# A change to a kernel

A Trainium2 kernel in raw Bass. Each change is traced through the code before it is run; then its result is given, and at the end why.

## The inputs

From the reference program:

~~~python
kernel_name = 'mk_perceiver_d2_seqx_r4_71cb23'
~~~

The reference program's inputs, by name, type and shape:

~~~text
x: float32 [2, 256, 256]
ctx_512: float32 [2, 4096, 128]
L0_xattn_Wq: float32 [256, 256]
L0_xattn_Wkv: float32 [512, 128]
L0_xattn_Wo: float32 [256, 256]
L0_attn_conv_w: float32 [256, 1, 4]
L0_attn_conv_b: float32 [256]
L0_attn_A: float32 [256, 16]
L0_attn_Bp_w: float32 [16, 256]
L0_attn_Bp_b: float32 [16]
L0_attn_Cp_w: float32 [16, 256]
L0_attn_Cp_b: float32 [16]
L0_attn_D: float32 [256]
L0_attn_gate_w: float32 [256, 256]
L0_attn_gate_b: float32 [256]
L0_attn_out_w: float32 [256, 256]
L0_attn_out_b: float32 [256]
L0_attn_ln_g: float32 [256]
L0_attn_ln_b: float32 [256]
L0_ffn_w_freq_real: float32 [256, 256]
L0_ffn_w_freq_imag: float32 [256, 256]
L0_ffn_bias: float32 [256]
L1_xattn_Wq: float32 [256, 256]
L1_xattn_bq: float32 [256]
L1_xattn_Wk: float32 [128, 256]
L1_xattn_bk: float32 [256]
L1_xattn_Wv: float32 [128, 256]
L1_xattn_bv: float32 [256]
L1_attn_wq: float32 [256, 256]
L1_attn_bq: float32 [256]
L1_attn_wk: float32 [256, 256]
L1_attn_bk: float32 [256]
L1_attn_wv: float32 [256, 256]
L1_attn_bv: float32 [256]
L1_attn_wo: float32 [256, 256]
L1_attn_bo: float32 [256]
L1_ffn_W1: float32 [8, 1024, 256]
L1_ffn_W2: float32 [8, 256, 1024]
L1_ffn_Wr: float32 [8, 256]
~~~

## The kernel

This version passes the check below. Parts that the changes do not touch are left out, as marked.

~~~python
from contextlib import ExitStack
import numpy as np
import concourse.bass as bass
from concourse import mybir
F32 = mybir.dt.float32
F32R = mybir.dt.float32r
U32 = mybir.dt.uint32
ALU = mybir.AluOpType
ACT = mybir.ActivationFunctionType
AX = mybir.AxisListType
P = 128
B, L, D = 2, 256, 256
T = B * L
NT = T // P
QT = L // P
KF = D // P
S, LAT = 4096, 128
H, DH = 16, 16
SCALE = DH ** -0.5
EPS = 1e-5
NST, TAPS = 16, 4
E, F = 8, 1024
FT = F // P
TOPU = 5
HU = H * TOPU
GH = 4
NG = B * H // GH
KT = S // P
CK = 1024
NC = S // CK
PK = 512
NPC = B * S // PK
RB = 3 * DH
RS = 2 * RB
VW = GH * (DH + 1)
UNITS = 32
MAX_STEPS = 27
TURN_STEP = 29
PRING = 4
ARENA = 11936
TURNS = {0: 1, 1: 2, 3: 3, 4: 4, 5: 5, 6: 6}
KST, VST = 16 * 2, 16
LOADQ, LOADK = 16 * 6, 16 * 3
VECS = ("L0_attn_conv_b", "L0_attn_D", "L0_attn_gate_b", "L1_xattn_bq", "L1_xattn_bk", "L1_attn_bq", "L1_attn_bk")
PACK = (("L0_attn_gate_w", D), ("L0_attn_out_w", D), ("L0_attn_Bp_w", NST), ("L0_attn_Cp_w", NST), ("L0_attn_Bp_w", NST),
        ("L0_attn_Cp_w", NST), ("L1_xattn_Wq", D), ("L1_xattn_Wk", LAT), ("L1_attn_wq", D), ("L1_attn_wk", D),
        ("L1_attn_wv", D), ("L1_attn_wo", D), ("L1_ffn_Wr", E), ("L0_attn_conv_w", TAPS), ("L0_attn_A", NST))
AS_IS = ("L1_xattn_Wq", "L0_attn_conv_w", "L0_attn_A")
ROWS = ("L0_attn_out_b", "L0_attn_ln_g", "L0_attn_ln_b", "L0_ffn_bias", "L1_xattn_bv", "L1_attn_bv", "L1_attn_bo",
        "L1_attn_bq")
def perceiver(nc, a):
    ctx = ExitStack()
    with ctx:
        def sb(name, shape, dt=F32):
            return ctx.enter_context(nc.sbuf_tensor(name, shape, dt))
        def sem(name):
            return ctx.enter_context(nc.semaphore(name))
        ps = ctx.enter_context(nc.psum_tensor("ps", [P, 8, 512], F32))
        def f32(v):
            return v.bitcast(F32)
        k_stack = sb("k_stack", [P, 2, 2, S], F32R)
        qm_stack = sb("qm_stack", [P, 2, 2, 2 * L], F32R)
        qe_stack = sb("qe_stack", [P, 2, 2, 2 * L], F32R)
        k_hi = sb("k_hi", [P, 2, 2, PK], F32R)
        k_lo = sb("k_lo", [P, 2, 2, PK], F32R)
        xn_hi = sb("xn_hi", [P, KF, T], F32R)[:, :, :]
        xn_lo = sb("xn_lo", [P, KF, T], F32R)[:, :, :]
        nm_t = sb("nm", [P, 8], F32R)
        ident_r = sb("ident_r", [P, P], F32R)
        bc_hl = sb("bc_hl", [64, T], F32R)
        sel_n = sb("sel_n", [64, 2 * NST], F32R)
        nm4 = sb("nm4", [1, L], F32R)
        ones_r = sb("ones_r", [1, P], F32R)
        q_hi = k_stack[:, 1, 0, 0:2 * T].rearrange("p (c t) -> p c t", c=2)
        q_lo = k_stack[:, 1, 0, 2 * T:4 * T].rearrange("p (c t) -> p c t", c=2)
        ident = sb("ident", [P, P])
        X = sb("X", [P, NT, D])
        xn = sb("xn", [P, NT, D])
        xnT = sb("xnT", [P, KF, T])
        stats = sb("stats", [P, NT, 6])
        mv = sb("mv", [P, NT, 2])
        minus_half = sb("minus_half", [P, NT])
        rstd = sb("rstd", [P, NT])
        w_a = sb("w_a", [P, KF, D])
        w_kv = sb("w_kv", [P, 2 * D])
        w_o = sb("w_o", [P, NG // B, D])
        w_all = sb("w_all", [P, KF, sum(n for _, n in PACK)])
        col = [0]
        def packed(*names):
            n = sum(w for _, w in names)
            v = w_all[:, :, col[0]:col[0] + n]
            col[0] += n
            return v
        w_gate, w_out, bc_w, w_q1, w_k1 = (packed(*PACK[i:j]) for i, j in ((0, 1), (1, 2), (2, 6), (6, 7), (7, 8)))
        w5 = [packed(PACK[i]) for i in range(8, 12)]
        w_r, conv_w, a_log = (packed(PACK[i]) for i in range(12, 15))
        bc_b = sb("bc_b", [64, 1])
        vecs = sb("vecs", [P, len(VECS), KF])
        a_dec = sb("a_dec", [P, KF, NST])
# ... lines 100 to 107 left out
        def carve(*shape):
            n = int(np.prod(shape))
            v = arena[:, off[0]:off[0] + n]
            off[0] += n
            assert off[0] <= ARENA, off[0]
            names = "abcd"[:len(shape)]
            if len(shape) == 1:
                return v
            return v.rearrange("p (%s) -> p %s" % (" ".join(names), " ".join(names)),
                               **{c: s for c, s in zip(names[1:], shape[1:])})
        v_grp = carve(2, KT, VW)
        probs = carve(PRING, 512)
        o_raw = carve(NG + 1, L)
        cx = carve(2, PK)
        v_stage = carve(2, NG // B, PK // P, VW)
        mxp = carve(8, NC)
        k_full = o_raw[:, 0:NG, :].rearrange("p g l -> p (g l)").rearrange("p (r k f) -> p r k f", r=2, k=2)
        off[0] = 0
        dft = carve(5, KF, D)
        wf = carve(2, KF, D)
        uf = carve(2, KF, D)
        assert off[0] <= 2 * KT * VW + PRING * 512 + (NG + 1) * L
        off[0] = 2 * KT * VW + PRING * 512 + (NG + 1) * L
        o_sum = carve(2, L)
        o_n = carve(NG, L)
        head_ones_t = sb("head_ones", [P, P])
        head_ones = head_ones_t[:, :]
# ... lines 135 to 186 left out
        w1, w2 = (carve(KF, F), w1_1), (w2_0, w2_1)
        parts6 = k_stack[:, :, :, :].rearrange("p a b k -> p (a b k)")
        def part6(i, par, n):
            lo = (4 * par + i) * KF * F
            return parts6[:, lo:lo + KF * F].rearrange("p (a b) -> p a b", a=n)
        w1_hi, w1_lo = ([part6(i, par, KF) for par in range(2)] for i in (0, 1))
        w2_hi, w2_lo = ([part6(i, par, FT) for par in range(2)] for i in (2, 3))
        stage1 = [v[:, :, :, :].rearrange("p a b k -> p (a b) k") for v in (qm_stack, qe_stack, k_hi, k_lo)]
        h_hi = [stage1[ft // 4][:, ft % 4, :] for ft in range(FT)]
        h_lo = [stage1[2 + ft // 4][:, ft % 4, :] for ft in range(FT)]
# ... lines 197 to 214 left out
        def flat6(v):
            return v.rearrange("p a b -> p (a b)")
        umask3 = sb("umask3", [HU, H, TOPU])
        umask = sb("umask", [HU, 8])
# ... lines 219 to 221 left out
        qd = nc.dram_tensor("q_parts", [2, NG, GH * DH, L], F32, kind="Internal").ap()
        kd = nc.dram_tensor("k_parts", [2, NG, GH * DH, S], F32, kind="Internal").ap()
        vd = nc.dram_tensor("v_parts", [NG, P, KT, VW], F32, kind="Internal").ap()
        sems = {}
        def s(name):
            if name not in sems:
                sems[name] = ctx.enter_context(nc.semaphore(name))
            return sems[name]
        block = ctx.enter_context(nc.Block())
        def scaled_rows(v, n):
            return v.unsqueeze(1).to_broadcast([P, n, D])
        @block.sync
        def _(sp):
# ... lines 235 to 242 left out
            def store_parts(b, nb, n, par):
                sp.wait_ge(s("kl_done"), 2 * n + 2)
                for i, part in enumerate((k_hi, k_lo)):
                    sp.dma_start(kd[i, 4 * b:4 * b + 4, :, bass.ds(nb * PK, PK)].rearrange(
                        "(c g) r k -> (g r) c k", g=2), f32(part[:, par, :, :])).then_inc(s(f"k_out{par}"), 16)
                sp.wait_ge(s("v_done"), 2 * n + 2 + 2)
                sp.dma_start(vd[4 * b:4 * b + 4, :, bass.ds(nb * 4, 4), :].rearrange("g p k v -> p g k v"),
                             v_stage[:, par, :, :, :]).then_inc(s(f"v_out{par}"), 16)
            def load_q(buf, name, g, par):
                for ab in range(2):
                    for blk, hl in enumerate((0, 0, 1)):
                        r = blk * 2 * DH + ab * DH
                        src = qd[hl, bass.ds(g, 1)].rearrange("g (r a d) q -> d (g r) a q", a=2, d=DH)[:, :, ab, :]
                        sp.dma_start(f32(buf[r:r + DH, par, :, ab * L:(ab + 1) * L]), src).then_inc(s(f"{name}{par}"), 16)
            def load_k(g, par, c):
                for blk, hl in enumerate((0, 1, 0)):
                    src = kd[hl, bass.ds(g, 1), :, c * CK:(c + 1) * CK].rearrange("g (r d) k -> d (g r) k", d=2 * DH)
                    sp.dma_start(f32(k_stack[blk * 2 * DH:(blk + 1) * 2 * DH, par, :, c * CK:(c + 1) * CK]), src
                                 ).then_inc(s(f"ks_in{par}{c}"), 16)
            def load_v(g, par):
                sp.dma_start(v_grp[:, par, :, :], vd[bass.ds(g, 1)].rearrange("g p k v -> p (g k) v")
                             ).then_inc(s(f"vs_in{par}"), 16)
            def chunk_traffic(b, nb, par, last=False):
                n = b * NPC // B + nb
                if not last:
                    sp.wait_ge(s("kv_ready"), 4 * n + 4)
                    load_ctx(n + 2, par)
                store_parts(b, nb, n, par)
            for n in range(NPC):
# ... lines 272 to 280 left out
                elif n == 3:
                    sp.wait_ge(s("q_out"), 16 * 2 * B)
                    sp.wait_ge(s("q_zero"), 1)
                    load_q(qm_stack, "qm_in", 0, 0)
                if n in (3, 5, 7, 9):
# ... lines 286 to 289 left out
                elif n == 11:
                    for p2 in range(2):
                        sp.wait_ge(s(f"v_out{p2}"), VST * (NC + 1))
                    sp.wait_ge(s("dft_done"), 1)
                    sp.wait_ge(s("q_zero"), 2)
                    load_q(qe_stack, "qe_in", 0, 0)
                    load_v(0, 0)
                elif n == 12:
# ... lines 298 to 300 left out
            for c in range(2, NC):
                load_k(1, 1, c)
            load_q(qe_stack, "qe_in", 1, 1)
            load_v(1, 1)
            for par in range(2):
                sp.wait_ge(s(f"k_out{par}"), KST * (NPC // 2 + 1))
                sp.wait_ge(s(f"v_out{par}"), VST * (NPC // 2 + 1))
            with sp.Fori(0, NG // 2 - 1) as i:
                for par in range(2):
                    g = i * 2 + par
                    sp.wait_ge(s("mx_ready"), (g + 1) * UNITS)
                    load_q(qm_stack, "qm_in", g + 2, par)
                    for c in range(NC):
                        sp.wait_ge(s("s_ready"), 2 * KT * g + 2 * (KT // NC) * (c + 1))
                        load_k(g + 2, par, c)
                    load_q(qe_stack, "qe_in", g + 2, par)
                    sp.wait_ge(s("pv_done"), KT * (g + 1) + 2)
                    load_v(g + 2, par)
# ... lines 319 to 325 left out
            def load_w1(e, par):
                sp.dma_start(w1[par].unsqueeze(1), a["w1T"][bass.ds(e, 1)].rearrange("e (c p) f -> p e c f", p=P)
                             ).then_inc(s(f"w1_in{par}"), 16)
            def load_w2(e, par):
                sp.dma_start(w2[par].unsqueeze(1), a["w2T"][bass.ds(e, 1)].rearrange("e (c p) d -> p e c d", p=P)
                             ).then_inc(s(f"w2_in{par}"), 16)
# ... lines 332 to 350 left out
            def step(ins):
                steps[0] += 1
                ins.then_inc(s("pool_step"), 1)
                pool.wait_ge(s("pool_step"), steps[0])
            def rstd_of(k):
                pool.wait_ge(s("ln_var"), k + 1)
                pool.tensor_tensor(rstd[:, :], mv[:, :, 1], minus_half[:, :], ALU.pow).then_inc(s("ln_rstd"), 1)
            def onezero(view, conds, fill=0.0):
                step(pool.memset(view, 1.0))
                for op, base, pat, mul in conds:
                    step(pool.affine_select(out=view, in_=view, compare_op=op, fill=fill, base=base,
                                            pattern=pat, channel_multiplier=mul))
# ... lines 363 to 412 left out
            def w1_low(e, par):
                pool.wait_ge(s("w1_hi_ready"), e + 1)
                pool.tensor_tensor(flat6(w1_lo[par]), flat6(w1[par]), f32(flat6(w1_hi[par])), ALU.subtract
                                   ).then_inc(s("w1_split"), 1)
            def w2_low(e, par):
                pool.wait_ge(s("w2_hi_ready"), e + 1)
                pool.tensor_tensor(flat6(w2_lo[par]), flat6(w2[par]), f32(flat6(w2_hi[par])), ALU.subtract
                                   ).then_inc(s("w2_split"), 1)
# ... lines 421 to 436 left out
            w2_low(0, 0)
            w1_low(1, 1)
            w2_low(1, 1)
            with pool.Fori(1, E // 2) as i:
                for par in range(2):
                    w1_low(2 * i + par, par)
                    w2_low(2 * i + par, par)
        @block.scalar
        def _(act):
            act.sem_inc(s("v_done"), 2)
            act.sem_inc(s("k_copied"), 2)
            act.sem_inc(s("p_ready"), 2)
            act.sem_inc(s("o_evac"), 1)
            act.sem_inc(s("hs_ready"), 4)
            act.wait_ge(s("x_in"), 16)
            act.dma_start(wf[:, :, :, :], a["freqT"].rearrange("m (c p) n -> p m c n", p=P)).then_inc(s("dft_in"), 16)
            act.dma_start(dft[:, :, :, :], a["dft"].rearrange("m (c p) n -> p m c n", p=P)).then_inc(s("dft_in"), 16)
            def xnT_0(k):
                act.wait_ge(s("ln_tr"), TURNS[k])
                act.activation(xnT[:, 0, :], ps[:, 6, :], ACT.Copy).then_inc(s("lnT_a"), 1)
            def project_out(n, par, turn, more=True):
                act.wait_ge(s(f"k_out{par}"), KST * (turn + 1))
                for k in range(2):
                    act.wait_ge(s("kv_ready"), 4 * n + k + 1)
                    act.activation(k_hi[:, par, k, :], ps[:, 4 + k, :], ACT.Copy)
                    act.activation(k_full[:, par, k, :], ps[:, 4 + k, :], ACT.Copy).then_inc(s("k_copied"), 1)
                act.wait_ge(s(f"v_out{par}"), VST * (turn + 1))
                for k in range(2):
                    act.wait_ge(s("kv_ready"), 4 * n + k + 3)
                    for kk in range(2):
                        dst = v_stage[:, par, :, 2 * k + kk, :].rearrange("p g (j v) -> p g j v", v=DH + 1)
                        src = ps[:, 6 + k, kk * D:(kk + 1) * D].rearrange("p (g j v) -> p g j v", g=4, j=GH)
                        ins = act.activation(dst[:, :, :, 0:DH], src, ACT.Copy)
                    ins.then_inc(s("v_done"), 1)
                    if k == 1 and more:
                        act.dma_start(cx[:, par, :], a["ctxT"][:, bass.ds((n + 2) * PK, PK)]
                                      ).then_inc(s(f"cx_in{par}"), 16)
            act.wait_ge(s("v_ones"), 1)
            for n in range(2):
                project_out(n, n, 0)
            act.wait_ge(s("ln_tr"), 1)
            act.activation(xnT[:, 0, :], ps[:, 2, :], ACT.Copy).then_inc(s("lnT_a"), 1)
            for c in range(KF):
                act.wait_ge(s("q_ready"), c + 1)
                act.activation(q_hi[:, c, :], ps[:, c, :], ACT.Copy).then_inc(s("q_hi_ready"), 1)
            project_out(2, 0, 1)
            act.wait_ge(s("uf_ready"), 1)
            act.activation(uf[:, :, :, :].rearrange("p a b c -> p (a b c)"),
                           ps[:, 0:2, :].rearrange("p a b -> p (a b)"), ACT.Copy).then_inc(s("uf_done"), 1)
            project_out(3, 1, 1)
            with act.Fori(1, NPC // 4 - 1) as i:
                for u4 in range(4):
                    project_out(4 * i + u4, u4 % 2, 2 * i + u4 // 2)
            for n in range(NPC - 4, NPC):
                project_out(n, n % 2, n // 2, more=n + 2 < NPC)
            act.dma_start(w_all[:, :, :], a["packed"].rearrange("(c p) n -> p c n", p=P)).then_inc(s("w_in"), 16)
            act.dma_start(w_v1[:, :], a["wv1"]).then_inc(s("w_in"), 16)
            act.dma_start(bc_b[:, :], a["bc_b"]).then_inc(s("w_in"), 16)
            act.dma_start(vecs[:, :, :], a["vecs"]).then_inc(s("w_in"), 16)
            act.dma_start(rows[:, :, :], a["rows"].unsqueeze(0).to_broadcast([P, len(ROWS), D])
                          ).then_inc(s("w_in"), 16)
            def exp_pass(g, par):
                for st in range(KT):
                    for bk in range(2):
                        act.wait_ge(s("s_ready"), 2 * KT * g + 2 * st + bk + 1)
                        act.wait_ge(s("pv_done"), KT * g + st + 1)
                        act.activation(probs[:, (2 * st + bk) % PRING, :], ps[:, 4 + bk, :], ACT.Exp,
                                       scale=SCALE).then_inc(s("p_ready"), 1)
                    if st == 2:
                        act.wait_ge(s("pv_done"), KT * g + 2)
                        act.activation(o_raw[:, bass.ds(g, 1), :], ps[:, 7 - par, 0:L].unsqueeze(1),
                                       ACT.Copy).then_inc(s("o_evac"), 1)
            act.wait_ge(s("kl_done"), 2 * NPC)
            act.wait_ge(s("pv_zero"), 1)
            with act.Fori(0, NG // 2 - 1) as i:
                for par in range(2):
                    exp_pass(2 * i + par, par)
            for par in range(2):
                exp_pass(NG - 2 + par, par)
            act.wait_ge(s("pv_done"), KT * NG + 2)
            act.activation(o_raw[:, NG, :], ps[:, 7, 0:L], ACT.Copy).then_inc(s("o_evac"), 1)
            act.wait_ge(s("w_in"), 16 * 5)
            act.activation(a_dec[:, :, :], a_log[:, :, :], ACT.Exp).then_inc(s("act_step"), 1)
            act.wait_ge(s("act_step"), 1)
            act.activation(a_dec[:, :, :], a_dec[:, :, :], ACT.Exp, scale=-1.0).then_inc(s("a_dec_ready"), 1)
            xnT_0(1)
            for c in range(KF):
                act.wait_ge(s("conv_ready"), c + 1)
                act.activation(u[:, c, :], conv[:, c, :], ACT.Silu).then_inc(s("u_ready"), 1)
            for c in range(KF):
                act.wait_ge(s("gate_mm"), c + 1)
                act.activation(gate[:, c, :], ps[:, c, :], ACT.Silu, bias=vecs[:, GB, c:c + 1]
                               ).then_inc(s("gate_ready"), 1)
            for n in range(NST):
                act.wait_ge(s("c_ready"), n + 1)
                if n >= 2:
                    act.wait_ge(s("hc_ready"), 2 * (n - 1))
                act.activation(c_bc[:, n % 2, :], ps[:, 2 + n % 2, :], ACT.Copy).then_inc(s("c_bc_ready"), 1)
            xnT_0(3)
            def w1_high(e, par, i):
                act.wait_ge(s(f"w1_in{par}"), 16 * (i + 1))
                act.activation(flat6(w1_hi[par]), flat6(w1[par]), ACT.Copy).then_inc(s("w1_hi_ready"), 1)
            def w2_high(e, par, i):
                act.wait_ge(s(f"w2_in{par}"), 16 * (i + 1))
                act.activation(flat6(w2_hi[par]), flat6(w2[par]), ACT.Copy).then_inc(s("w2_hi_ready"), 1)
            xnT_0(4)
            for c in range(KF):
                act.wait_ge(s("q1_mm"), c + 1)
                act.activation(q1T[:, c, :], ps[:, c, :], ACT.Identity, bias=vecs[:, BQ1, c:c + 1]
                               ).then_inc(s("q1_ready"), 1)
            for b in range(B):
                for un in range(8):
                    k = b * 8 + un
                    act.wait_ge(s("s4_ready"), k + 1)
                    if k >= 2:
                        act.wait_ge(s("av4_done"), k - 1)
                        act.wait_ge(s("p4_summed"), k - 1)
                    act.activation(p4[:, k % 2, :], ps[:, 4 + 2 * (k % 2):6 + 2 * (k % 2), :].rearrange(
                        "p a b -> p (a b)"), ACT.Exp).then_inc(s("p4_ready"), 1)
            xnT_0(5)
            for c in range(KF):
                act.wait_ge(s("qk5_mm"), c + 1)
                ins = act.activation(qT5[:, c, :], ps[:, c, :], ACT.Identity, bias=vecs[:, BQ5, c:c + 1])
            ins.then_inc(s("q5_ready"), 1)
            for c in range(KF):
                act.wait_ge(s("qk5_mm"), c + 3)
                ins = act.activation(kT5[:, c, :], ps[:, 2 + c, :], ACT.Identity, bias=vecs[:, BK5, c:c + 1])
            ins.then_inc(s("k5_ready"), 1)
            w1_high(0, 0, 0)
            for b in range(B):
                act.wait_ge(s("ss5_ready"), b + 1)
                act.wait_ge(s("nm5_ready"), b + 1)
                act.activation(p5[0:HU, b, :], ps[0:HU, 2 + b, 0:L], ACT.Exp, scale=SCALE, bias=c5[0:HU, b, 0:1],
                               accum_out=sum5[0:HU, b:b + 1]).then_inc(s("p5_ready"), 1)
            xnT_0(6)
            w2_high(0, 0, 0)
            act.wait_ge(s("r_ready"), 1)
            act.activation(p6.rearrange("p a b -> p (a b)"), r6.rearrange("p a b -> p (a b)"), ACT.Exp
                           ).then_inc(s("r_exp"), 1)
            def expert(e, between):
                for ft in range(FT):
                    act.wait_ge(s("hm_ready"), FT * e + ft + 1)
                    act.wait_ge(s("h_split"), FT * e + ft + 1)
                    act.activation(h_f[:, ft % 4, :], ps[:, ft % 4, :], ACT.Silu).then_inc(s("hs_ready"), 1)
                    if ft in between:
                        between[ft]()
            def w2_next(e, par, i):
                act.wait_ge(s("y_ready"), e)
                w2_high(e + 1, 1 - par, i)
# ... lines 586 to 593 left out
        def _(pe):
            def mm(out, lhsT, rhs, start=True, stop=True):
                return pe.matmul(out, lhsT, rhs, start=start, stop=stop, skip_group_check=True)
            pe.sem_inc(s("pv_done"), 2)
            def transpose_xn(k, bank=6):
                pe.wait_ge(s("ln_xn"), TURNS[k])
                for c in range(KF):
                    for j in range(NT):
                        ins = pe.transpose(ps[:, bank + c, j * P:(j + 1) * P], xn[:, j, c * P:(c + 1) * P], ident[:, :])
                ins.then_inc(s("ln_tr"), 1)
                pe.wait_ge(s("lnT_a"), TURNS[k])
                pe.wait_ge(s("lnT_d"), TURNS[k])
            def project(par, i, m):
                n = 2 * i + par
                if m == 0:
                    pe.wait_ge(s(f"cx_in{par}"), 16 * (i + 1))
                if m < 2:
                    pe.wait_ge(s("k_copied"), 2 * n + m + 1)
                    ins = mm(ps[:, 4 + m, :], w_kv[:, m * P:(m + 1) * P], cx[:, par, :])
                else:
                    pe.wait_ge(s("v_done"), 2 * n + m - 1)
                    for kk in range(2):
                        t = 2 * (m - 2) + kk
                        ins = mm(ps[:, 4 + m, kk * D:(kk + 1) * D], cx[:, par, t * P:(t + 1) * P], w_kv[:, D:2 * D])
                ins.then_inc(s("kv_ready"), 1)
            pe.wait_ge(s("wkv_in"), 16)
            for n in range(2):
                for m in range(4):
                    project(n, 0, m)
            pe.wait_ge(s("pool_step"), 3)
            transpose_xn(0, 2)
            pe.wait_ge(s("w0_in"), 16)
            for m in range(KF):
                for c in range(KF):
                    ins = mm(ps[:, m, :], w_a[:, c, m * P:(m + 1) * P], xnT[:, c, :], c == 0, c == KF - 1)
                ins.then_inc(s("q_ready"), 1)
            for m in range(4):
                project(0, 1, m)
            pe.wait_ge(s("dft_in"), 32)
            pe.wait_ge(s("q_hi_ready"), KF)
            pe.wait_ge(s("q_lo_ready"), KF)
            terms = (((0, 0), (1, 2)), ((0, 1), (1, 0)))
            for r in range(2):
                for m in range(KF):
                    n = 0
                    for wi, ti in terms[r]:
                        for c in range(KF):
                            ins = mm(ps[:, r, m * D:(m + 1) * D], wf[:, wi, c, m * P:(m + 1) * P], dft[:, ti, c, :],
                                     n == 0, n == 3)
                            n += 1
            ins.then_inc(s("uf_ready"), 1)
            for m in range(4):
                project(1, 1, m)
            pe.wait_ge(s("uf_done"), 1)
            for m in range(KF):
                n = 0
                for r in range(2):
                    for c in range(KF):
                        ins = mm(ps[:, 2, m * D:(m + 1) * D], dft[:, 3 + r, c, m * P:(m + 1) * P], uf[:, r, c, :],
                                 n == 0, n == 3)
                        n += 1
            ins.then_inc(s("m_mm"), 1)
            def max_half(g, par, k):
                un, hf = k // 2, k % 2
                c, j, qt = un // 8, (un % 8) // 2, un % 2
                if k == 0:
                    pe.wait_ge(s(f"qm_in{par}"), LOADQ * grp(g, par))
                if k % 16 == 0:
                    pe.wait_ge(s(f"ks_in{par}{c}"), LOADK * grp(g, par))
                if k == 0 and not (isinstance(g, int) and g == 0):
                    pe.wait_ge(s("nm_row"), g)
                if hf == 0:
                    pe.wait_ge(s("mx_used"), UNITS * g + un + 1)
                q0 = (j % 2) * L + qt * P
                k0 = c * CK + hf * 512
                ins = mm(ps[:, 2 * (un % 2) + hf, :], qm_stack[0:RS, par, j // 2, q0:q0 + P],
                         k_stack[0:RS, par, j // 2, k0:k0 + 512])
                if hf == 1:
                    ins.then_inc(s("mx_ready"), 1)
            def grp(g, par):
                if isinstance(g, int):
                    return g // 2 + 1
                return loads[0]
            loads = [None]
            def max_turn(g):
                pe.wait_ge(s("nm_ready"), g + 1)
                for c in range(8):
                    ins = mm(ps[0:1, c // 4, (c % 4) * P:(c % 4 + 1) * P], nm_t[:, c:c + 1], ident_r[:, :])
                ins.then_inc(s("nmt_ready"), 1)
            def scores(g, par, st, bk):
                if st == 0 and bk == 0:
                    pe.wait_ge(s(f"qe_in{par}"), LOADQ * grp(g, par))
                    pe.wait_ge(s("nm_row"), (g + 1))
                pe.wait_ge(s("p_ready"), 2 * KT * g + 2 * st + bk + 1)
                for ab in range(2):
                    ins = mm(ps[:, 4 + bk, ab * L:(ab + 1) * L],
                             k_stack[0:RS + 1, par, bk, st * P:(st + 1) * P],
                             qe_stack[0:RS + 1, par, bk, ab * L:(ab + 1) * L])
                ins.then_inc(s("s_ready"), 1)
            def values(g, par, st):
                if st == 0:
                    pe.wait_ge(s(f"vs_in{par}"), 16 * grp(g, par))
                    pe.wait_ge(s("o_evac"), g + 1)
                pe.wait_ge(s("p_ready"), 2 * KT * g + 2 * st + 4)
                for j in range(GH):
                    ins = mm(ps[32 * j:32 * j + DH + 1, 6 + par, 0:L],
                             v_grp[:, par, st, j * (DH + 1):(j + 1) * (DH + 1)],
                             probs[:, (2 * st + j // 2) % PRING, (j % 2) * L:(j % 2 + 1) * L], st == 0, st == KT - 1)
                ins.then_inc(s("pv_done"), 1)
            def halves_at(st, slot):
                return [k for k in range(2 * UNITS) if 3 * k * MAX_STEPS // (2 * UNITS) == 3 * st + slot]
            def group_pass(g, par, following, load_now, load_next):
                def max_part(st, slot):
                    if following:
                        loads[0] = load_next
                        for k in halves_at(st, slot):
                            max_half(g + 1, 1 - par, k)
                def scores_part(st, bk):
                    if st + 1 < KT:
                        loads[0] = load_now
                        scores(g, par, st + 1, bk)
                    elif following:
                        loads[0] = load_next
                        scores(g + 1, 1 - par, 0, bk)
                for st in range(KT):
                    scores_part(st, 0)
                    max_part(st, 0)
                    scores_part(st, 1)
                    max_part(st, 1)
                    if following and st == TURN_STEP:
                        max_turn(g + 1)
                    loads[0] = load_now
                    values(g, par, st)
                    max_part(st, 2)
            un = 0
            for n in range(4, NPC):
                for m in range(4):
                    project(n % 2, n // 2, m)
                    if n >= 5 and m >= 1 and un < UNITS:
                        if un == 0:
                            pe.wait_ge(s("m_ready"), 1)
                        max_half(0, 0, 2 * un)
                        max_half(0, 0, 2 * un + 1)
                        un += 1
            max_turn(0)
            pe.wait_ge(s("k_copied"), 2 * NPC + 2)
            pe.wait_ge(s("v_done"), 2 * NPC + 2)
            pe.wait_ge(s("pv_zero"), 1)
            pe.wait_ge(s("ones_rows"), 2)
            for bk in range(2):
                scores(0, 0, 0, bk)
            with pe.Fori(0, NG // 2 - 1) as i:
                group_pass(2 * i, 0, True, i + 1, i + 1)
                group_pass(2 * i + 1, 1, True, i + 1, i + 2)
            group_pass(NG - 2, 0, True, NG // 2, NG // 2)
            group_pass(NG - 1, 1, False, NG // 2, NG // 2)
            pe.wait_ge(s("o_evac"), NG + 2)
            pe.wait_ge(s("masks_ready"), 1)
            for g in range(NG):
                if g >= 2:
                    pe.wait_ge(s("o_norm"), g - 1)
                mm(ps[:, g % 2, 0:L], head_ones, o_raw[:, g + 1, :]).then_inc(s("o_sums"), 1)
            pe.wait_ge(s("wo_in"), 16 * GH)
            for j in range(NT):
                b = j // QT
                pe.wait_ge(s("o_norm"), 4 * (b + 1))
                for g in range(4):
                    ins = mm(ps[:, 2 + j // 2, (j % 2) * D:(j % 2 + 1) * D], o_n[:, 4 * b + g, (j % 2) * P:(j % 2 + 1) * P],
                             w_o[:, g, :], g == 0, g == 3)
            ins.then_inc(s("y1_ready"), 1)
            transpose_xn(1)
            pe.wait_ge(s("w_in"), 16 * 5)
            for m in range(KF):
                for c in range(KF):
                    ins = mm(ps[:, m, :], w_gate[:, c, m * P:(m + 1) * P], xnT[:, c, :], c == 0, c == KF - 1)
                ins.then_inc(s("gate_mm"), 1)
            pe.wait_ge(s("u_ready"), KF)
            for c in range(KF):
                ins = mm(ps[0:64, 2, :], bc_w[:, c, :], u[:, c, :], c == 0, c == KF - 1)
            ins.then_inc(s("bc_mm"), 1)
            pe.wait_ge(s("gate_ready"), KF)
            pe.wait_ge(s("bc_ready"), 1)
            def add_states(n):
                for c in range(KF):
                    k = KF * n + c
                    pe.wait_ge(s("hc_ready"), k + 1)
                    mm(ps[:, 4 + c, :], ident[:, :], hc[:, k % 4, :], n == 0, n == NST - 1).then_inc(s("hc_used"), 1)
            for n in range(NST):
                if n >= 2:
                    pe.wait_ge(s("b_used"), n - 1)
                mm(ps[:, n % 2, :], sel_n[:, n:n + 1].to_broadcast([64, P]), bc_hl[:, :]).then_inc(s("b_ready"), 1)
                if n >= 2:
# ... lines 786 to 818 left out
            for b in range(B):
                pe.wait_ge(s("c4_in"), 32 * (b + 1))
                for un in range(8):
                    k = b * 8 + un
                    qt, c = un // 4, un % 4
                    if k >= 2:
                        pe.wait_ge(s("mx4_used"), k - 1)
                    if b and un < 2:
                        pe.wait_ge(s("p4_ready"), 8 * b)
                    for hf in range(2):
# ... lines 829 to 836 left out
                def scores4(un):
                    k = b * 8 + un
                    if un >= 2:
                        pe.wait_ge(s("p4_ready"), k - 1)
                    for t in range(4):
                        kt = 4 * un + t
                        o = ps[:, 4 + 2 * (k % 2) + t // 2, (t % 2) * L:(t % 2 + 1) * L]
                        mm(o, ctxT[:, kt * P:(kt + 1) * P], qpT[:, b * L:(b + 1) * L], True, False)
                        ins = mm(o, ones_r[:, :], nm4[:, :], False, True)
                    ins.then_inc(s("s4_ready"), 1)
                def values4(un):
                    k = b * 8 + un
                    pe.wait_ge(s("p4_ready"), k + 1)
                    for t in range(4):
                        kt = 4 * un + t
                        ins = mm(ps[:, 0, 0:L], ctxN[:, kt, :], p4[:, k % 2, t * L:(t + 1) * L], kt == 0, kt == KT - 1)
                    ins.then_inc(s("av4_done"), 1)
# ... lines 854 to 945 left out
            with pe.Fori(0, E // 2) as i:
                for par in range(2):
# ... lines 948 to 959 left out
                    for ft in range(FT):
                        pe.wait_ge(s("h_split"), FT * e + ft + 1 + 4)
                        for j in range(NT):
                            n = 0
                            for v, w in ((h_hi, w2_hi), (h_hi, w2_lo), (h_lo, w2_hi)):
                                ins = mm(ps[:, 4 + j, 0:D], v[ft][:, j * P:(j + 1) * P], w[par][:, ft, :],
                                         ft == 0 and n == 0, ft == FT - 1 and n == 2)
                                n += 1
                    ins.then_inc(s("y_ready"), 1)
        @block.vector
        def _(dve):
            steps = [0]
            def step(ins):
                steps[0] += 1
                ins.then_inc(s("dve_step"), 1)
                dve.wait_ge(s("dve_step"), steps[0])
            dve.sem_inc(s("mx_used"), 2)
            dve.sem_inc(s("y_used"), NT)
            dve.sem_inc(s("h_split"), 4)
            def tiles(bank):
                return ps[:, bank:bank + 2, :].rearrange("p a (b d) -> p (a b) d", d=D)
            def layernorm(k, src, transposed=True):
                for j in range(NT):
                    ins = dve.bn_stats(stats[:, j, :], src[:, j, :])
                step(ins)
                for j in range(NT):
                    ins = dve.bn_aggr(mv[:, j, :], stats[:, j, :])
                step(ins)
                dve.tensor_scalar(mv[:, :, 1], mv[:, :, 1], EPS, None, ALU.add).then_inc(s("ln_var"), 1)
                dve.wait_ge(s("ln_rstd"), k + 1)
                for j in range(NT):
                    ins = dve.tensor_scalar(xn[:, j, :], src[:, j, :], mv[:, j, 0:1], rstd[:, j:j + 1],
                                            ALU.subtract, ALU.mult)
                if not transposed:
                    step(ins)
                    return
                ins.then_inc(s("ln_xn"), 1)
            def xnT_1(k):
                dve.wait_ge(s("ln_tr"), TURNS[k])
                dve.tensor_copy(xnT[:, 1, :], ps[:, 7, :]).then_inc(s("lnT_d"), 1)
            dve.memset(v_stage, 1.0).then_inc(s("v_ones"), 1)
            dve.wait_ge(s("x_in"), 16)
            layernorm(0, X)
            dve.memset(f32(qm_stack[:, :, :, :]), 0.0).then_inc(s("q_zero"), 1)
            dve.wait_ge(s("ln_tr"), 1)
            dve.tensor_copy(xnT[:, 1, :], ps[:, 3, :]).then_inc(s("lnT_d"), 1)
            for c in range(KF):
                dve.wait_ge(s("q_hi_ready"), c + 1)
                dve.tensor_tensor(q_lo[:, c, :], ps[:, c, :], f32(q_hi[:, c, :]), ALU.subtract
                                  ).then_inc(s("q_lo_ready"), 1)
            dve.memset(f32(qe_stack[:, :, :, :]), 0.0).then_inc(s("q_zero"), 1)
            dve.memset(w_o[:, :, :], 0.0).then_inc(s("wo_zero"), 1)
            dve.memset(f32(k_stack[RS:RS + 1, 0, :, :]), 1.0).then_inc(s("ones_rows"), 1)
            dve.wait_ge(s("q_out"), 16 * 2 * B)
            dve.memset(f32(k_stack[RS:RS + 1, 1, :, :]), 1.0).then_inc(s("ones_rows"), 1)
            dve.wait_ge(s("m_mm"), 1)
            dve.tensor_copy(m_dft[:, :, :].rearrange("p a b -> p (a b)"), ps[:, 2, :]).then_inc(s("m_ready"), 1)
            dve.wait_ge(s("m_ready"), 1)
            dve.sem_inc(s("dft_done"), 1)
            def max_pass(g, par):
                for un in range(UNITS):
                    c, j, qt = un // 8, (un % 8) // 2, un % 2
                    dve.wait_ge(s("mx_ready"), UNITS * g + un + 1)
                    dve.tensor_reduce(mxp[:, 2 * j + qt, c:c + 1],
                                      ps[:, 2 * (un % 2):2 * (un % 2) + 2, :].rearrange("p a b -> p (a b)"),
                                      AX.X, ALU.max).then_inc(s("mx_used"), 1)
                dve.wait_ge(s("mx_used"), UNITS * (g + 1) + 2)
                dve.tensor_reduce(nm_t[:, :], mxp, AX.X, ALU.max, negate=True).then_inc(s("nm_ready"), 1)
                dve.wait_ge(s("nmt_ready"), g + 1)
                dve.tensor_copy(qe_stack[RS:RS + 1, par, :, :], ps[0:1, 0:2, :]).then_inc(s("nm_row"), 1)
            dve.wait_ge(s("q_zero"), 2)
            max_pass(0, 0)
            dve.wait_ge(s("v_done"), 2 * NPC + 2)
            dve.memset(ps[:, 6:8, 0:L], 0.0).then_inc(s("pv_zero"), 1)
            with dve.Fori(0, NG // 2 - 1) as i:
                for par in range(2):
                    max_pass(2 * i + par + 1, 1 - par)
            max_pass(NG - 1, 1)
            for g in range(NG):
                dve.wait_ge(s("o_sums"), g + 1)
                step(dve.reciprocal(o_sum[:, g % 2, :], ps[:, g % 2, 0:L]))
                dve.tensor_tensor(o_n[:, g, :], o_raw[:, g + 1, :], o_sum[:, g % 2, :], ALU.mult
                                  ).then_inc(s("o_norm"), 1)
            dve.wait_ge(s("y1_ready"), 1)
            step(dve.tensor_tensor(X[:, :, :], X[:, :, :], tiles(2), ALU.add))
            layernorm(1, X)
            for c in range(KF):
                step(dve.memset(xpad[:, c, :, 0:TAPS - 1], 0.0))
            dve.wait_ge(s("ln_tr"), 2)
            xnT_1(1)
            dve.wait_ge(s("lnT_d"), 2)
            dve.wait_ge(s("lnT_a"), 2)
            dve.wait_ge(s("w_in"), 16 * 5)
            for c in range(KF):
                step(dve.tensor_copy(xpad[:, c, :, TAPS - 1:], xnT[:, c, :].rearrange("p (b l) -> p b l", b=B)))
                cv = conv[:, c, :].rearrange("p (b l) -> p b l", b=B)
                step(dve.tensor_scalar(cv, xpad[:, c, :, 0:L], conv_w[:, c, 0:1], vecs[:, CB, c:c + 1],
                                       ALU.mult, ALU.add))
                for t in range(1, TAPS):
                    ins = dve.scalar_tensor_tensor(cv, xpad[:, c, :, t:t + L], conv_w[:, c, t:t + 1], cv,
                                                   ALU.mult, ALU.add)
                    if t < TAPS - 1:
                        step(ins)
                ins.then_inc(s("conv_ready"), 1)
            dve.wait_ge(s("bc_mm"), 1)
            step(dve.tensor_scalar(bcf[0:64, :], ps[0:64, 2, :], bc_b[:, 0:1], None, ALU.add))
            step(dve.tensor_copy(bc_hl[:, :], bcf[0:64, :]))
            dve.tensor_tensor(bc_hl[32:64, :], bcf[32:64, :], f32(bc_hl[32:64, :]), ALU.subtract
                              ).then_inc(s("bc_ready"), 1)
            dve.wait_ge(s("u_ready"), KF)
            dve.wait_ge(s("a_dec_ready"), 1)
            k = 0
            for n in range(NST):
                dve.wait_ge(s("b_ready"), n + 1)
                if n >= 2:
                    dve.wait_ge(s("h_ready"), KF * (n - 1))
                for c in range(KF):
                    ins = dve.tensor_tensor(b_in[:, 2 * (n % 2) + c, :], u[:, c, :], ps[:, n % 2, :], ALU.mult)
                    if c == KF - 1:
                        ins.then_inc(s("b_used"), 1)
                dve.wait_ge(s("b_used"), n + 1)
                for c in range(KF):
                    if k >= 4:
                        dve.wait_ge(s("hc_ready"), k - 3)
                    for b in range(B):
                        ins = dve.tensor_tensor_scan(h_st[:, k % 4, b * L:(b + 1) * L],
                                                     a_dec[:, c, n:n + 1].to_broadcast([P, L]),
                                                     b_in[:, 2 * (n % 2) + c, b * L:(b + 1) * L], 0.0, ALU.mult, ALU.add)
                    ins.then_inc(s("h_ready"), 1)
                    k += 1
            dve.wait_ge(s("h_ready"), k)
# ... lines 1091 to 1104 left out
            def add_rows(i):
                step(dve.tensor_tensor(X[:, :, :], X[:, :, :], scaled_rows(rows[:, i, :], NT), ALU.add))
# ... lines 1107 to 1255 left out
_LAYOUT = {
# ... lines 1257 to 1266 left out
def dft_tables():
    k = np.arange(D)
    w = 2 * np.pi * ((k[:, None] * k[None, :]) % D) / D
    c, sn = np.cos(w), np.sin(w)
    return np.stack([c, sn, -sn, c / D, sn / D]).astype(np.float32)
def kernel(**inputs):
    import concourse.bacc as _bacc
# ... lines 1274 to 1288 left out
    for name, v in arrays.items():
        a[name[3:]] = nc.dram_tensor(name, v.shape, mybir.dt.from_np(v.dtype), kind="ExternalInput").ap()
    a["out"] = nc.dram_tensor("out", (T, D), F32, kind="ExternalOutput").ap()
    perceiver(nc, a)
    r = _run(nc, [arrays], core_ids=[0])
    return r.results[0]["out"].reshape(B, L, D)
~~~

## The check

Each version is built for the chip and then run in the instruction-level simulator with its race detector on. The run must end, and the outputs must be finite and agree with the reference within bounds. A version can fail by a data race, a semaphore race, a deadlock, NaN or inf, wrong values, a read of memory that it has not written, or a refusal by the build. The simulator fills memory that was never written with NaN and refuses most reads of bytes that still belong to an earlier tile. The race detector takes semaphore waits and drains, with what follows from them, as order. Queue order serves between TensorE's matmuls and transposes, except in the row-tile case below; on another engine it does not order a compute instruction's write after an earlier compute instruction's read, whatever the distance. It also counts as data races, when nothing orders them, two engines on one PSUM bank and 32-partition quadrant, reads included; two matmuls from different row tiles of one tiling mode into one bank and quadrant; and two Pool instructions in which different Q7 cores both read or both write the same 16 partitions, the cores being counted from each operand's start partition. A wait on an engine's compute instruction covers its earlier compute instructions. Most reads of SBUF or PSUM bytes last written under another tensor's name are refused, padding included.

## Change 1, to the kernel above

~~~diff
--- before.py
+++ after.py
@@ -34,8 +34,8 @@
 RS = 2 * RB
 VW = GH * (DH + 1)
 UNITS = 32
-MAX_STEPS = 27
-TURN_STEP = 29
+MAX_SLOTS = 86
+TURN_SLOT = 29, 2
 PRING = 4
 ARENA = 11936
 TURNS = {0: 1, 1: 2, 3: 3, 4: 4, 5: 5, 6: 6}
@@ -495,24 +495,31 @@
             act.dma_start(vecs[:, :, :], a["vecs"]).then_inc(s("w_in"), 16)
             act.dma_start(rows[:, :, :], a["rows"].unsqueeze(0).to_broadcast([P, len(ROWS), D])
                           ).then_inc(s("w_in"), 16)
-            def exp_pass(g, par):
+            def max_row(g, par):
+                act.wait_ge(s("nmt_ready"), g + 1)
+                act.activation(qe_stack[RS:RS + 1, par, 1, :], ps[0:1, 1, :], ACT.Copy).then_inc(s("nm_row_b"), 1)
+            def exp_pass(g, par, following=True):
                 for st in range(KT):
                     for bk in range(2):
                         act.wait_ge(s("s_ready"), 2 * KT * g + 2 * st + bk + 1)
                         act.wait_ge(s("pv_done"), KT * g + st + 1)
                         act.activation(probs[:, (2 * st + bk) % PRING, :], ps[:, 4 + bk, :], ACT.Exp,
                                        scale=SCALE).then_inc(s("p_ready"), 1)
+                    if st == TURN_SLOT[0] and following:
+                        max_row(g + 1, 1 - par)
                     if st == 2:
                         act.wait_ge(s("pv_done"), KT * g + 2)
                         act.activation(o_raw[:, bass.ds(g, 1), :], ps[:, 7 - par, 0:L].unsqueeze(1),
                                        ACT.Copy).then_inc(s("o_evac"), 1)
+            act.wait_ge(s("q_zero"), 2)
+            max_row(0, 0)
             act.wait_ge(s("kl_done"), 2 * NPC)
             act.wait_ge(s("pv_zero"), 1)
             with act.Fori(0, NG // 2 - 1) as i:
                 for par in range(2):
                     exp_pass(2 * i + par, par)
             for par in range(2):
-                exp_pass(NG - 2 + par, par)
+                exp_pass(NG - 2 + par, par, par == 0)
             act.wait_ge(s("pv_done"), KT * NG + 2)
             act.activation(o_raw[:, NG, :], ps[:, 7, 0:L], ACT.Copy).then_inc(s("o_evac"), 1)
             act.wait_ge(s("w_in"), 16 * 5)
@@ -662,6 +669,7 @@
                     pe.wait_ge(s(f"ks_in{par}{c}"), LOADK * grp(g, par))
                 if k == 0 and not (isinstance(g, int) and g == 0):
                     pe.wait_ge(s("nm_row"), g)
+                    pe.wait_ge(s("nm_row_b"), g)
                 if hf == 0:
                     pe.wait_ge(s("mx_used"), UNITS * g + un + 1)
                 q0 = (j % 2) * L + qt * P
@@ -685,11 +693,8 @@
                     pe.wait_ge(s(f"qe_in{par}"), LOADQ * grp(g, par))
                     pe.wait_ge(s("nm_row"), (g + 1))
                 pe.wait_ge(s("p_ready"), 2 * KT * g + 2 * st + bk + 1)
-                for ab in range(2):
-                    ins = mm(ps[:, 4 + bk, ab * L:(ab + 1) * L],
-                             k_stack[0:RS + 1, par, bk, st * P:(st + 1) * P],
-                             qe_stack[0:RS + 1, par, bk, ab * L:(ab + 1) * L])
-                ins.then_inc(s("s_ready"), 1)
+                mm(ps[:, 4 + bk, :], k_stack[0:RS + 1, par, bk, st * P:(st + 1) * P], qe_stack[0:RS + 1, par, bk, :]
+                   ).then_inc(s("s_ready"), 1)
             def values(g, par, st):
                 if st == 0:
                     pe.wait_ge(s(f"vs_in{par}"), 16 * grp(g, par))
@@ -701,13 +706,15 @@
                              probs[:, (2 * st + j // 2) % PRING, (j % 2) * L:(j % 2 + 1) * L], st == 0, st == KT - 1)
                 ins.then_inc(s("pv_done"), 1)
             def halves_at(st, slot):
-                return [k for k in range(2 * UNITS) if 3 * k * MAX_STEPS // (2 * UNITS) == 3 * st + slot]
+                return [k for k in range(2 * UNITS) if k * MAX_SLOTS // (2 * UNITS) == 3 * st + slot]
             def group_pass(g, par, following, load_now, load_next):
                 def max_part(st, slot):
                     if following:
                         loads[0] = load_next
                         for k in halves_at(st, slot):
                             max_half(g + 1, 1 - par, k)
+                        if (st, slot) == TURN_SLOT:
+                            max_turn(g + 1)
                 def scores_part(st, bk):
                     if st + 1 < KT:
                         loads[0] = load_now
@@ -720,8 +727,6 @@
                     max_part(st, 0)
                     scores_part(st, 1)
                     max_part(st, 1)
-                    if following and st == TURN_STEP:
-                        max_turn(g + 1)
                     loads[0] = load_now
                     values(g, par, st)
                     max_part(st, 2)
@@ -1026,7 +1031,7 @@
                 dve.wait_ge(s("mx_used"), UNITS * (g + 1) + 2)
                 dve.tensor_reduce(nm_t[:, :], mxp, AX.X, ALU.max, negate=True).then_inc(s("nm_ready"), 1)
                 dve.wait_ge(s("nmt_ready"), g + 1)
-                dve.tensor_copy(qe_stack[RS:RS + 1, par, :, :], ps[0:1, 0:2, :]).then_inc(s("nm_row"), 1)
+                dve.tensor_copy(qe_stack[RS:RS + 1, par, 0, :], ps[0:1, 0, :]).then_inc(s("nm_row"), 1)
             dve.wait_ge(s("q_zero"), 2)
             max_pass(0, 0)
             dve.wait_ge(s("v_done"), 2 * NPC + 2)
~~~

### Trace

1. The diff, in order.
 - Constants: `MAX_STEPS`/`TURN_STEP` become `MAX_SLOTS = 86` and `TURN_SLOT = 29, 2`.
 - Scalar: new `max_row` copies PSUM bank 1, partition 0, into `qe_stack[96, par, 1, :]` and increments the new semaphore `nm_row_b`. It is called once before all `exp_pass` calls for group 0, and inside `exp_pass` at st 29 for group g+1. The last call has `following` False.
 - PE `max_half`: an added wait on `nm_row_b` at k == 0.
 - PE `scores`: two 256-column matmuls become one of 512 columns, in bank 4+bk.
 - PE `halves_at`: new spacing. `max_turn(g+1)` moves into `max_part` at slot (29, 2), after `values`.
 - Vector: the copy of the row shrinks to bank 0 and `qe_stack[96, par, 0, :]`, incrementing `nm_row`.

2. Is the wider matmul legal and equal? The output `ps[:, 4 + bk, :]` is 512 fp32, 2 KiB, exactly one bank, which the Trainium skill's PSUM page gives as the limit. The moving operand is `qe_stack[0:97, par, bk, :]`, 97 x 512, with both old ab halves contiguous and the same stationary operand. Each old matmul had start and stop true on disjoint columns, so the results are the same. `s_ready` still rises once per (st, bk). Closed.

3. Does every half still run before the turn? `k*86//64`: k=0 gives 0 and k=1 gives 1; k=2 gives 2, k=3 gives 4; k=32 gives 43 (st 14, slot 1); k=63 gives 5418//64 = 84, that is st 28, slot 0. All 64 fall below 96, and all precede slot index 3*29+2 = 89. k grows in order, so hf 0 and 1 stay paired in order. Closed.

4. Can the moved turn deadlock against the new ACT wait? In group g, `max_row(g + 1, ...)` waits for `nmt_ready` >= g+2 after both exps of st 29, that is after 60 exps of the group. PE, before the turn, runs `values(g, par, 29)`, which waits `p_ready` >= 64g+62. With the initial 2 that needs 64g+60 exps, all issued by ACT before `max_row`. `max_turn(g+1)` then waits `nm_ready` >= g+2. DVE reaches it once `mx_ready` counts 32 units of g+1, finished at st 28. PE then increments `nmt_ready` without needing a later exp. Scores for st 30 were issued at st 29, so ACT continues. No cycle. For g = NG-1, `following` is False on PE and ACT alike. The totals match: `max_row` for groups 0 to 7, `max_turn` for 0 to 7.

5. Banks in the turn: `max_turn` writes c//4, so banks 0 and 1. DVE now reads only bank 0 and ACT only bank 1, so these two engines do not meet. The next PE writer of bank 1 is `max_half` of the next group. Its k == 0 waits for both `nm_row` >= g and `nm_row_b` >= g. For g=1, that means DVE's and ACT's first copies. After the last group, `mm(ps[:, g % 2, 0:L], head_ones, ...)` follows `o_evac` >= NG+2, the last ACT instruction of the exps, which covers `max_row(7)`. Closed.

6. ACT's write of partition 96 against earlier accesses. The DVE zeroing of `qe_stack` is covered by `act.wait_ge(s("q_zero"), 2)`. The loads fill rows up to 95 only (blk 2: 64 + 16 + 16 = 96), so row 96 is not theirs. Earlier PE reads of the same par, two groups back, precede `nmt_ready` on the in-order PE. Closed. The Copy into F32R from PSUM resembles `k_hi`'s, a 4-byte dtype.

7. Who orders PE's read of `qe_stack[96, par, 1, :]` after ACT's write? `scores` waits only on
 `pe.wait_ge(s("nm_row"), (g + 1))` at st 0, bk 0, which is now the DVE half alone. For bk = 1 only `p_ready` might help.
 Steady case: scores(g+1, ., 0, 0) waits `p_ready` >= 64(g+1)+1, so 64(g+1)-1 exps are complete. The last covered exp is st 31, bk 0 of group g, issued after `max_row(g+1)` at st 29. A wait on an engine's compute instruction covers its earlier compute instructions, so the row is ordered. For g=0 to group 1: 63 exps done, `max_row(1)` came after the 60th. Group 7 from group 6: same, with `following` true. Closed for groups 1 to 7.

8. The same question for group 0. scores(0, 0, 0, 0) waits `p_ready` >= 1 and scores(0, 0, 0, 1) waits `p_ready` >= 2. Both are met by `act.sem_inc(s("p_ready"), 2)` at ACT's start, so no exp is implied. `max_row(0, 0)` is issued after all `project_out` calls and the weight DMAs, and it waits for `nmt_ready` >= 1, which PE raises in `max_turn(0)`. PE's remaining waits before the scores:
 - `k_copied` >= 2*NPC+2: last increment in `project_out`, before `max_row`.
 - `v_done` >= 2*NPC+2: likewise.
 - `pv_zero` >= 1: DVE, whose own waits include `nmt_ready`, `v_done`; nothing from `max_row`.
 - `ones_rows` >= 2: DVE, earlier.
 - `qe_in0`: a load by SP.
 - `nm_row` >= 1: DVE's bank 0 copy.
 None follows from ACT's increment of `nm_row_b`.

9. Is a later wait early enough? The first PE wait on `nm_row_b` is in `max_half(1, 1, 0)`, reached from `max_part(0, 0)` in the first `group_pass`. By then `scores(0, 0, 0, 1)` has been issued by the `for bk in range(2)` loop ahead of the Fori, and scores(0,0,1,0) too. So scores(0, 0, 0, 1) reads partition 96, bk 1 of par 0 with no order against ACT's write. Later bk 1 scores (st 1) come after the `nm_row_b` wait and are safe. One pair remains exposed, on every run.

10. Could the left-out lines supply that order? The omitted PE and ACT sections lie elsewhere; `scores`, `max_turn` and the calls between them are printed whole. The omitted SP and Pool lines could matter only through semaphores PE waits on here. The SP-fed one, `qe_in0` at `LOADQ * 1`, comes from the load at n == 11, printed, well before the turn.

11. Weighing. Step 8's fault is a missing order between an ACT write and a PE read of SBUF in group 0, present on any schedule. If PE were to read early it would see the zero fill, finite but lacking the max shift, so a value fault would be only a possible consequence. No deadlock, illegal operand or unwritten read was found. The forecast is a data race report on `qe_stack` row 96, half 1, at the first bk 1 scores.

Verdict before the run: it fails with a data race (chance of passing: 4 in 100).

### Result

The version failed with a data race.

~~~text
RaceCondition: Single-core race (core 0)
READ(qe_stack) without proper synchronization with prior op WRITE(qe_stack) which is Activation instruction #154, but this READ is only synchronized with Activation instructions through #148.
Prior Instruction I-1057 : ACT Activation wait:S[nmt_ready]>=1 out=[dt.float32r@qe_stack_set+197120:[[2048, 1], [1, 512]]] in=[dt.float32@ps_set+512:[[4096, 1], [1, 512]], 0, 1, 0] func=ActivationFunctionType.Copy  update:S[nm_row_b]++1
Current Instruction I-2989 :  PE Matmult wait:S[p_ready]>=2 out=[dt.float32@ps_set+2560:[[4096, 128], [1, 512]]] in=[dt.float32r@qe_stack_set+512:[[2048, 97], [1, 512]], dt.float32r@k_stack_set+4096:[[16384, 97], [1, 128]]] start_tensor_calc=True stop_tensor_calc=True tile_size=(128, 128) tile_position=(0, 0)  update:S[s_ready]++1
~~~

## Trying a fix

Step 8 found this fault. Activation #154 is `max_row(0, 0)`, writing half 1 of `qe_stack` row 96; PE I-2989 is `scores(0, 0, 0, 1)`, whose `p_ready` >= 2 is met by the initial increment. PE needs `nm_row_b` before it, and `scores` itself serves every group.

~~~diff
--- before.py
+++ after.py
@@ -693,4 +693,5 @@
                     pe.wait_ge(s(f"qe_in{par}"), LOADQ * grp(g, par))
                     pe.wait_ge(s("nm_row"), (g + 1))
+                    pe.wait_ge(s("nm_row_b"), g + 1)
                 pe.wait_ge(s("p_ready"), 2 * KT * g + 2 * st + bk + 1)
                 mm(ps[:, 4 + bk, :], k_stack[0:RS + 1, par, bk, st * P:(st + 1) * P], qe_stack[0:RS + 1, par, bk, :]
~~~

Both writers of row 96 now precede the first scores of each group. The new risk is deadlock: in group 0 ACT needs only `q_zero` and `nmt_ready`, which PE raises earlier. Afterwards the scores at st 31 wait for `max_row(g + 1, 1 - par)`, released by the turn at st 29. Counts match at g + 1 for all eight groups. A second hidden fault is possible, but the traced bank and row handovers hold. Chance of passing: 93 in 100.

The patched version passed the check.

The run confirms that waiting for `nm_row_b` closes the reported pair and causes no deadlock in the simulator; the patched version was not run on a chip. It cures the fault with slightly more order than needed: `scores(0, 0, 0, 0)` reads half 0, yet now waits for half 1. "ACT needs only" is too narrow: `project_out`'s waits, such as `kv_ready`, come before `max_row(0, 0)`.

## Why change 1 failed

The deciding rule comes from the code and the message: one engine's read must be ordered after another engine's write that it needs, by a wait on the writer's semaphore or by other waits that follow from that write. The Trainium skill's overview says that engines run in parallel and synchronise only through semaphores. Before the change, one Vector copy wrote both halves and raised `nm_row`, which `scores` awaited at bk 0. A chip is exposed too: PE could read the zero fill instead of the negated maxima. That is not run.

The trace in hindsight. Steps 8 and 9 decided it, and both hold: the preset `p_ready` increments leave the first two scores without any exp to wait for, and the first wait on `nm_row_b` is issued too late for group 0. Step 7's count also holds, so in groups 1 to 7 the added wait supplies order that `p_ready` already implied. The patched version's pass settles, for the simulator, the doubts closed in steps 2 to 6. Step 10 rested partly on left-out lines; the message bears out that they supply no order.

To carry over. When one engine's write of an operand is split between two engines with separate semaphores, check that the first read of each half is ordered after its own writer, directly or through another wait that covers that write. Discount any wait that preset increments already meet on the first pass.
